# A change to a kernel

A Trainium2 kernel in raw Bass. Each change is traced through the code before it is run; then its result is given, and at the end why.

## The inputs

From the reference program:

~~~python
kernel_name = 'mk_decoder_preln_d2_seqx_r8_2d64e8'
~~~

The reference program's inputs, by name, type and shape:

~~~text
x: float32 [32, 64, 128]
ctx_512: float32 [32, 64, 64]
itok_BxS2xS_0_7: int32 [32, 64, 64]
L0_attn_wq: float32 [128, 128]
L0_attn_bq: float32 [128]
L0_attn_wk: float32 [128, 128]
L0_attn_bk: float32 [128]
L0_attn_wv: float32 [128, 128]
L0_attn_bv: float32 [128]
L0_attn_wo: float32 [128, 128]
L0_attn_bo: float32 [128]
L0_xattn_Wq: float32 [128, 1024]
L0_xattn_Wk: float32 [64, 1024]
L0_xattn_Wv: float32 [64, 1024]
L0_xattn_Wo: float32 [1024, 128]
L0_xattn_bo: float32 [128]
L0_ffn_W1: float32 [128, 32]
L0_ffn_b1: float32 [32]
L0_ffn_W2: float32 [32, 8]
L0_ffn_b2: float32 [8]
L0_ffn_Wa: float32 [8, 128, 512]
L0_ffn_Wb: float32 [8, 512, 128]
L1_attn_Wq: float32 [128, 128]
L1_attn_Wk: float32 [128, 128]
L1_attn_Wv: float32 [128, 128]
L1_attn_Wo: float32 [128, 128]
L1_attn_norm_w: float32 [16]
L1_xattn_proj_in: float32 [8, 256, 128]
L1_xattn_proj_out: float32 [8, 128, 256]
L1_ffn_Wr: float32 [128, 16]
L1_ffn_br: float32 [16]
L1_ffn_W1: float32 [16, 128, 512]
L1_ffn_W3: float32 [16, 128, 512]
L1_ffn_W2: float32 [16, 512, 128]
L1_ffn_gamma: float32 [16, 128]
L1_ffn_beta: float32 [16, 128]
~~~

## The kernel

This version passes the check below. Parts that the changes do not touch are left out, as marked.

~~~python
from contextlib import ExitStack
import numpy as np
import concourse.bass as bass
from concourse import mybir
from concourse.alu_op_type import AluOpType as ALU
ACT = mybir.ActivationFunctionType
AX = mybir.AxisListType
F32 = mybir.dt.float32
I32 = mybir.dt.int32
U32 = mybir.dt.uint32
F32R = mybir.dt.float32r
B, S, D = 32, 64, 128
P = 128
T = B * S // P
EPS = 1e-5
H0, DH0 = 16, 8
HX, DX = 16, 64
CD = 64
JX = HX * CD // P
# ... lines 20 to 24 left out
CAP = T * P
SPARE_ROW = E1 * CAP
IDLE = K1 * B * S
CONST_WIDTHS = [P, P + H0, H1, P, P, E1, SLOTS, E1, K1 * T, 1]
G = 4
GROUPS = T // G
WHOLE = -(-((GROUPS - 1) * G * P * K1 - E1 * (P - 1)) // P)
PIECE = 2
ANSWERS = 4
PIECES = T // PIECE
# ... lines 35 to 41 stand in the diff
        self.sem, self.unit, self.n = sem, unit, 0
    def on(self, instruction):
        instruction.then_inc(self.sem, self.unit)
        self.n += self.unit
        return self.n
class NormSemaphores:
    def __init__(self, sem, name):
        self.moments, self.root, self.normed = sem(f"{name}_moments"), sem(f"{name}_root"), sem(f"{name}_normed")
        self.turned, self.moved = sem(f"{name}_turned"), sem(f"{name}_moved")
class Norm:
    def __init__(self, sems, base, buffers, turn, h_of, hT_of, rounds=False):
        self.h, self.stat, self.mv, self.ve, self.rstd = buffers
        self.turn, self.h_of, self.hT_of, self.rounds = turn, h_of, hT_of, rounds
        self.moments, self.root = sems.moments, sems.root
        self.normed, self.turned, self.moved, self.base = sems.normed, sems.turned, sems.moved, base
def build(nc, a, out):
# ... lines 58 to 61 left out
    with ctx:
        def sem(name):
            return ctx.enter_context(nc.semaphore(name))
        def sb(name, shape, dt=F32, at=None):
            return (at or ctx).enter_context(nc.sbuf_tensor(name, shape, dt))
        def twice(name, shape, dt=F32, at=None):
            return [sb(f"{name}{u}", shape, dt, at) for u in range(2)]
        def row(src, parts=P):
            return src.rearrange("(o n) -> o n", o=1).to_broadcast([parts, src.shape[0]])
        PE, DVE, ACTE, POOL, SP = nc.tensor, nc.vector, nc.scalar, nc.gpsimd, nc.sync
        banks = ctx.enter_context(nc.psum_tensor("banks", [P, 8, 512], F32))
        bank = [banks[:, k, :] for k in range(8)]
        X = sb("X", [P, T, D])
        HT2 = sb("HT2", [P, 2, T * P])
        HT, HT_low = (HT2[:, k, :].rearrange("p (t n) -> p t n", t=T) for k in range(2))
        consts = sb("consts", [P, a["consts"].shape[1]])
        cut = iter(np.cumsum([0] + CONST_WIDTHS).tolist())
        ident, same_head0, head_of1, causal, before, ids, slot_start, first_rows, places_of, idle_place = (
            consts[:, c:c + w] for c, w in zip(cut, CONST_WIDTHS))
        neghalf = sb("neghalf", [P, H1])
        hT = twice("hT", [P, P])
        o_tok, oT = twice("o_tok", [P, D]), twice("oT", [P, P])
        norm_sets = [tuple(twice(f"{name}_{k}_", [P, w]) for name, w in (("h", D), ("stat", 6), ("mv", 2), ("ve", 1), ("rstd", 1)))
# ... lines 85 to 87 left out
        narrow_mem = sb("narrow_mem", [P, 2 * E0 * F0])
        wza = narrow_mem[:, 0:E0 * F0].rearrange("p (e f) -> p e f", e=E0)
        wzb = narrow_mem[:, E0 * F0:].rearrange("p (e c d) -> p e c d", e=E0, d=D)
        w2e = narrow_mem[:].rearrange("p (e d) -> p e d", d=D)
        wpi, wpo = sb("wpi", [P, EX, FX]), sb("wpo", [P, EX, CX, D])
        rw1, rw2, rb1, rb2 = sb("rw1", [P, R0]), sb("rw2", [R0, E0]), sb("rb1", [R0, 1]), sb("rb2", [B, E0])
        wqk1, wv1, wo1, nw1 = sb("wqk1", [P, 2, D]), sb("wv1", [P, D]), sb("wo1", [P, 2, D]), sb("nw1", [P, 1])
        wr, br = sb("wr", [P, E1]), sb("br", [P, E1])
        chosen, weight = sb("chosen", [P, T, S], I32), sb("weight", [P, T, CD])
        picked, gate = sb("picked", [P, G, S]), sb("gate", [P, T, EX])
        ghid = twice("ghid", [P, C0, G * P])
        wz = ExitStack()
        wza_high, wza_low = sb("wza_high", [P, E0 * F0], at=wz), sb("wza_low", [P, E0 * F0], at=wz)
# ... lines 101 to 107 stand in the diff
        w1a = ExitStack()
        wqT, wkT, wvT = (sb(n, [P, JX, P], at=w1a) for n in ("wqT", "wkT", "wvT"))
# ... lines 110 to 118 stand in the diff
        w3 = ExitStack()
        rh, zl, one = sb("rh", [R0, B], at=w3), sb("zl", [B, E0], at=w3), sb("one", [B, 1], at=w3)
        best, share0 = sb("best", [B, 8], at=w3), sb("share0", [B, K0, S], at=w3)
        best_at, best_atf, zone_start = sb("best_at", [B, 8], U32, at=w3), sb("best_atf", [B, 8], at=w3), sb("zone_start", [B, 8], at=w3)
        hots0, both0 = sb("hots0", [B, K0, E0], at=w3), sb("both0", [B, E0], at=w3)
        size0_i = sb("size0_i", [B, E0], I32, at=w3)
        size0, end0, ones0 = sb("size0", [B, E0], at=w3), sb("end0", [B, E0], at=w3), sb("ones0", [B, B], at=w3)
        half_at, halves, row_start = sb("half_at", [B, K0], at=w3), sb("halves", [B, 7, E1], at=w3), sb("row_start", [B, 1], at=w3)
        in_half = sb("in_half", [B, K0, 7 * E1], at=w3)
        zslot_row, zslot_zone = sb("zslot_row", [1, ZHALVES], U32, at=w3), sb("zslot_zone", [1, ZSLOTS], U32, at=w3)
        zslot_w = sb("zslot_w", [P, ZSLOTS], at=w3)
        zx = twice("zx", [P, 2, P], at=w3)
        zhid, zhidT = twice("zhid", [P, F0], at=w3), twice("zhidT", [P, C0, P], at=w3)
        zy, YT = twice("zy", [P, D], at=w3), sb("YT", [P, B * S], at=w3)
# ... lines 133 to 136 left out
        rows = twice("rows", [P, G, K1, D + 1])
# ... lines 138 to 141 left out
        best8, best8_at, best8_f = sb("best8", [P, T, 8]), sb("best8_at", [P, G, 8], U32), sb("best8_f", [P, K1, G])
        row_at = sb("row_at", [P, K1, G], U32)
        place = sb("place", [P, G, E1])
        shares = sb("shares", [P, K1, T])
# ... lines 146 to 154 left out
        kT, qT = twice("kT", [P, P], at=w4), twice("qT", [P, P], at=w4)
        v1 = [sb(f"v1_{u}", [P, H1, 2 * D1], at=w4) for u in range(3)]
# ... lines 157 to 164 left out
        rt1 = [m[:] for m in twice("rt1_", [P, H1], at=w4)]
# ... lines 166 to 170 left out
        xg, yn = twice("xg", [P, D + 1], at=w6), [sb(f"yn{u}", [P, D], at=w6) for u in range(ANSWERS)]
        places, answer_at = sb("places", [P, SLOTS], at=w6), [sb(f"answer_at{u}", [P, 1], U32, at=w6) for u in range(ANSWERS)]
        aside, gb = twice("aside", [P, 1], at=w6), twice("gb", [P, 2 * D], at=w6)
# ... lines 174 to 176 left out
        got = w13[:].rearrange("p k f -> p (k f)")[:, 0:T * K1 * D].rearrange("p (t k d) -> p t k d", k=K1, d=D)
        pe_end, dve_end, act_end, pool_end = sem("pe_end"), sem("dve_end"), sem("act_end"), sem("pool_end")
        first_ld, cx_ld, r_ld = Tally(sem("first_loaded"), 16), Tally(sem("cross_weights_loaded"), 16), Tally(sem("router_loaded"), 16)
        a_ld, t_ld = Tally(sem("causal_weights_loaded"), 16), Tally(sem("router1_loaded"), 16)
        zones_ld, ens_ld = Tally(sem("zone_weights_loaded"), 16), Tally(sem("ensemble_weights_loaded"), 16)
# ... lines 182 to 184 left out
        filled = Tally(sem("filled"))
        folded, fold_moved_v, fold_moved_a = sem("folded"), sem("fold_moved_by_vector"), sem("fold_moved_by_scalar")
        stream_norms, store_norms = NormSemaphores(sem, "stream_norm"), NormSemaphores(sem, "store_norm")
        n0 = Norm(stream_norms, 0, norm_sets[0], bank[0][:, 0:P], lambda n: norm_sets[0][0][n % 2][:], lambda n: hT[n % 2][:])
        n0_added = sem("n0_added")
# ... lines 190 to 197 stand in the diff
        summed, shared, p_turned, p_moved = (sem(n) for n in ("summed", "shared", "p_turned", "p_moved"))
        mixed, mix_moved, projectedx, streamedx = (sem(n) for n in ("mixed", "mix_moved", "projectedx", "streamedx"))
        wza_rounded, wza_lowered = sem("wza_rounded"), sem("wza_lowered")
        z_step, z_raised, z_hid, z_logits = Tally(sem("zone_step")), sem("zone_raised"), sem("zone_hid"), sem("zone_logits")
        z_tanh, pad_made, z_ranked, z_listed = sem("zone_tanh"), sem("pad_made"), sem("zone_ranked"), sem("zone_slots_listed")
# ... lines 203 to 206 left out
        n1 = Norm(stream_norms, 2 * T, norm_sets[0], bank[3][:, 3 * P:4 * P], lambda n: norm_sets[0][0][n % 2][:], lambda n: hT[n % 2][:])
        ne = Norm(store_norms, T, norm_sets[1], bank[7][:, 0:P], lambda n: norm_sets[1][0][n % 2][:], lambda n: HT[:, n, :], rounds=True)
# ... lines 209 to 218 left out
        r_rooted, r_turned, r_moved = sem("r_rooted"), sem("r_turned"), sem("r_moved")
# ... lines 220 to 228 left out
        def run(step, n, count=T):
            if 0 <= n < count:
                step(n)
# ... lines 232 to 236 left out
        def norm_moments(z, n):
            if n > 1:
                DVE.wait_ge(z.normed, z.base + n - 1)
                DVE.wait_ge(z.moments, 3 * (z.base + n - 1))
            DVE.bn_stats(z.stat[n % 2][:], X[:, n, :]).then_inc(z.moments, 1)
        def norm_gather(z, n):
            DVE.wait_ge(z.moments, 3 * (z.base + n) + 1)
            if n > 1:
                DVE.wait_ge(z.normed, z.base + n - 1)
            DVE.bn_aggr(z.mv[n % 2][:], z.stat[n % 2][:]).then_inc(z.moments, 1)
        def norm_invert(z, n):
            DVE.wait_ge(z.moments, 3 * (z.base + n) + 2)
            if n > 1:
                DVE.wait_ge(z.root, z.base + n - 1)
            DVE.tensor_scalar(z.ve[n % 2][:], z.mv[n % 2][:, 1:2], EPS, None, ALU.add).then_inc(z.moments, 1)
        def norm_root(z, n):
            POOL.wait_ge(z.moments, 3 * (z.base + n + 1))
            if n > 1:
                POOL.wait_ge(z.normed, z.base + n - 1)
            POOL.tensor_tensor(z.rstd[n % 2][:], z.ve[n % 2][:], neghalf[:, 0:1], ALU.pow).then_inc(z.root, 1)
        def norm_apply(z, n):
            DVE.wait_ge(z.root, z.base + n + 1)
            DVE.wait_ge(z.moments, 3 * (z.base + n + 1))
            if n > 1:
                DVE.wait_ge(z.turned, z.base + n - 1)
            DVE.tensor_scalar(z.h_of(n), X[:, n, :], z.mv[n % 2][:, 0:1], z.rstd[n % 2][:, 0:1],
                              ALU.subtract, ALU.mult).then_inc(z.normed, 1)
        def norm_turn(z, n):
            PE.wait_ge(z.normed, z.base + n + 1)
            if n > 0:
                PE.wait_ge(z.moved, z.base + n)
            PE.transpose(z.turn, z.h_of(n), ident).then_inc(z.turned, 1)
        def norm_move(z, n):
# ... lines 270 to 276 stand in the diff
            first_ld.on(SP.dma_start(wq0[:], a["L0_attn_wq"]))
            first_ld.on(SP.dma_start(wkv0[:, 0:D], a["L0_attn_wk"]))
            first_ld.on(SP.dma_start(wkv0[:, D:2 * D], a["L0_attn_wv"]))
        def scalar_first():
            first_ld.on(ACTE.dma_start(wo0[:], a["L0_attn_wo"]))
            first_ld.on(ACTE.dma_start(bq0[:], a["L0_attn_bq"].rearrange("(n o) -> n o", o=1)))
            first_ld.on(ACTE.dma_start(bkv0[:, 0:D], row(a["L0_attn_bk"])))
            first_ld.on(ACTE.dma_start(bkv0[:, D:2 * D], row(a["L0_attn_bv"])))
            first_ld.on(ACTE.dma_start(bo0[:], row(a["L0_attn_bo"])))
# ... lines 286 to 292 stand in the diff
        def sync_weights():
            cx_ld.on(SP.dma_start(wqT[:], a["L0_xattn_WqT"].rearrange("(j p) n -> p j n", p=P)))
# ... lines 295 to 304 stand in the diff
            r_ld.on(SP.dma_start(rb2[:], row(a["L0_ffn_b2"], B)))
            a_ld.on(SP.dma_start(wqk1[:, 0, :], a["L1_attn_WqT"]))
            a_ld.on(SP.dma_start(wqk1[:, 1, :], a["L1_attn_WkT"]))
            a_ld.on(SP.dma_start(wv1[:], a["L1_attn_WvT"]))
# ... lines 309 to 317 left out
            zones_ld.on(SP.dma_start(wza, a["L0_ffn_Wa"].rearrange("e d f -> d e f")))
            zones_ld.on(SP.dma_start(wzb.rearrange("p e c d -> p (e c) d"), a["L0_ffn_Wb"].rearrange("e (c p) d -> p (e c) d", p=P)))
            ens_ld.on(SP.dma_start(wpi[:], a["proj_inT"]))
            ens_ld.on(SP.dma_start(wpo[:].rearrange("p e c i -> p (e c) i"), a["proj_outT"].rearrange("e (c p) i -> p (e c) i", p=P)))
        def lin_project(n):
            u = n % 2
            PE.wait_ge(n0.moved, n0.base + n + 1)
# ... lines 325 to 327 left out
            PE.matmul(bank[1][:, 0:P], wq0[:], hT[u][:], start=True, stop=True).then_inc(q_made, 1)
            PE.matmul(bank[2][:, 0:2 * D], hT[u][:], wkv0[:], start=True, stop=True).then_inc(kv_made, 1)
        def lin_sums(n):
# ... lines 331 to 335 left out
            for b in range(2):
                rows_b = slice(b * S, b * S + S)
                PE.matmul((bank[3], bank[7])[b][:, 0:D + H0], kf[u][rows_b, :], kvb[u][rows_b, D:], start=True, stop=True).then_inc(sums_made, 1)
# ... lines 339 to 356 left out
        def tensor_linear():
            PE.wait_ge(filled.sem, filled.n)
            PE.wait_ge(first_ld.sem, first_ld.n)
            for m in range(T + 7):
# ... lines 361 to 407 left out
        def lin_stream(n):
            DVE.wait_ge(projected0, n + 1)
            DVE.wait_ge(n0_added, n + 1)
            DVE.tensor_tensor(X[:, n, :], X[:, n, :], bank[6][:, 0:P], ALU.add).then_inc(streamed0, 1)
# ... lines 412 to 415 left out
        def vector_linear():
            DVE.wait_ge(filled.sem, filled.n)
            DVE.wait_ge(first_ld.sem, first_ld.n)
            for m in range(T + 7):
                run(lin_norm_apply, m - 1)
                run(lambda n: norm_moments(n0, n), m)
                run(lin_mask, m - 4)
                run(lambda n: norm_gather(n0, n), m)
                run(lin_guard, m - 5)
                run(lambda n: norm_invert(n0, n), m)
# ... lines 426 to 431 left out
        def lin_norm_move(n):
            if n > 1:
                ACTE.wait_ge(kv_made, n - 1)
            norm_move(n0, n)
        def lin_turn_move(n):
# ... lines 437 to 439 left out
            ACTE.activation(oT[n % 2][:], bank[5][:, 0:P], ACT.Copy).then_inc(o_moved0, 1)
        def lin_exps(n):
# ... lines 442 to 445 left out
            ACTE.activation(q_exps[u][:], bank[1][:, 0:P], ACT.Exp, bias=bq0[:, 0:1]).then_inc(parts_made, 1)
            ACTE.activation(q_pos[u][:], bank[1][:, 0:P], ACT.Relu, bias=bq0[:, 0:1]).then_inc(parts_made, 1)
            ACTE.wait_ge(biased, n + 1)
            ACTE.activation(k_exps[u][:], kvb[u][:, 0:D], ACT.Exp).then_inc(parts_made, 1)
            ACTE.activation(k_pos[u][:], kvb[u][:, 0:D], ACT.Relu).then_inc(parts_made, 1)
        def scalar_linear():
            ACTE.wait_ge(filled.sem, filled.n)
            ACTE.wait_ge(first_ld.sem, first_ld.n)
            ACTE.preload_act_table(ACT.Exp)
            for m in range(T + 7):
# ... lines 456 to 459 left out
        def lin_add(n):
            POOL.wait_ge(n0.normed, n0.base + n + 1)
            POOL.tensor_tensor(X[:, n, :], X[:, n, :], bo0[:], ALU.add).then_inc(n0_added, 1)
        def pool_linear():
            POOL.wait_ge(filled.sem, filled.n)
            POOL.wait_ge(first_ld.sem, first_ld.n)
            for m in range(T + 7):
                run(lin_add, m - 1)
                run(lambda n: norm_root(n0, n), m)
            POOL.drain().then_inc(pool_end, 1)
# ... lines 470 to 500 stand in the diff
        def cross_score(n):
            u = n % 2
            PE.wait_ge(q_moved, 2 * n + 2)
# ... lines 504 to 520 stand in the diff
                m.then_inc(p_turned, 1)
        def cross_mix(n):
            u = n % 2
# ... lines 524 to 567 stand in the diff
                                  ALU.subtract).then_inc(shifted, 1)
# ... lines 569 to 575 stand in the diff
                DVE.tensor_reduce(tot[u][:, heads], pr[u][:, heads, :], AX.X, ALU.add).then_inc(summed, 1)
                DVE.wait_ge(summed, 4 * n + 2 * k + 1)
                DVE.reciprocal(tot[u][:, heads], tot[u][:, heads]).then_inc(summed, 1)
# ... lines 579 to 585 stand in the diff
            norm_apply(nx, n)
        def zone_norm_apply(n):
# ... lines 588 to 660 stand in the diff
            POOL.tensor_tensor(X[:, n, :], X[:, n, :], box[:], ALU.add).then_inc(nx_added, 1)
        def zone_add(n):
            POOL.wait_ge(nz.normed, nz.base + n + 1)
            POOL.tensor_tensor(X[:, n, :], X[:, n, :], norm_sets[1][0][n % 2][:], ALU.add).then_inc(nz_added, 1)
# ... lines 665 to 671 stand in the diff
        def zone_remainder(n):
            part = slice(n * ZONE_PART, (n + 1) * ZONE_PART)
            POOL.wait_ge(wza_rounded, n + 1)
# ... lines 675 to 709 stand in the diff
        def zone_numbers(engine, kind, table, first, count, last):
            _, values = nc.values_load_multi_w_load_instructions(
                table[0:1, first:first + count], [kind], min_val=0, max_val=last,
                skip_runtime_bounds_check_because="the tables are kept within these bounds where they are made")
            return values
        def zone_widen(n, zone):
            x, x_low = (zx[n % 2][:, k, :].bitcast(F32R) for k in range(2))
            w, w_low = (m[:, bass.ds(zone, F0)].bitcast(F32R) for m in (wza_high, wza_low))
# ... lines 718 to 730 left out
        def zone_narrow(n, zone):
# ... lines 732 to 734 left out
            for c in range(C0):
                m = PE.matmul(bank[4 + n % 2][:, 0:D], zhidT[n % 2][:, c, :], narrow_mem[:, bass.ds(zone + (E0 * F0 + c * D), D)],
# ... lines 737 to 761 left out
        def tensor_zones():
# ... lines 763 to 765 left out
            PE.wait_ge(zones_ld.sem, zones_ld.n)
# ... lines 767 to 786 left out
        def zone_move(n):
# ... lines 788 to 790 left out
            ACTE.activation(zhidT[n % 2][:], bank[2 + n % 2][:].rearrange("p (c n) -> p c n", c=C0), ACT.Copy).then_inc(z_moved, 1)
        def zone_weigh(n):
# ... lines 793 to 795 left out
            ACTE.activation(zy[n % 2][:], bank[4 + n % 2][:, 0:D], ACT.Copy, scale=zslot_w[:, n:n + 1]).then_inc(z_weighed, 1)
        def scalar_zones():
# ... lines 798 to 800 left out
            ACTE.activation(rh[:], bank[6][0:R0, 0:B], ACT.Tanh, bias=rb1[:, 0:1], scale=1.0 / S).then_inc(z_tanh, 1)
            ACTE.wait_ge(z_step.sem, z_at["shifted"])
            ACTE.activation(best[:, 0:K0], best[:, 0:K0], ACT.Exp).then_inc(z_raised, 1)
# ... lines 804 to 811 left out
        def vector_zone_routes():
            z = z_step
            first3 = slice(0, K0)
            DVE.wait_ge(filled.sem, filled.n)
# ... lines 816 to 834 left out
            z.on(DVE.tensor_reduce(both0[:], hots0[:].rearrange("b k e -> b e k"), AX.X, ALU.add))
            z_at["counted"] = z.n
            z.on(DVE.tensor_scalar(best[:, first3], best[:, first3], one[:, 0:1], None, ALU.subtract))
            z_at["shifted"] = z.n
# ... lines 839 to 854 left out
            z.on(DVE.tensor_reduce(half_at[:], hots0[:], AX.X, ALU.add))
            DVE.wait_ge(z_raised, 1)
            z.on(DVE.tensor_reduce(one[:], best[:, first3], AX.X, ALU.add))
# ... lines 858 to 870 left out
        def zone_add_up(n, rows_at):
            DVE.wait_ge(z_y_turned, n + 1)
            for g in range(2):
                if n > 0 or g > 0:
                    DVE.wait_ge(z_added, 2 * n + g)
                there = bass.ds(rows_at[g], S)
                DVE.tensor_tensor(YT[:, there], YT[:, there], bank[6 + n % 2][:, g * S:(g + 1) * S], ALU.add).then_inc(z_added, 1)
        def gate_make(g, e, n):
            tiles = slice(g * G, (g + 1) * G)
# ... lines 880 to 884 left out
            DVE.tensor_reduce(gate[:, tiles, e:e + 1], picked[:], AX.X, ALU.add).then_inc(gate_step, 1)
        def vector_zones():
# ... lines 887 to 889 left out
            DVE.wait_ge(filled.sem, filled.n)
# ... lines 891 to 898 left out
            for g in range(GROUPS):
                tiles = slice(g * G, (g + 1) * G)
                DVE.wait_ge(z_back, g + 1)
                DVE.tensor_tensor(X[:, tiles, :], X[:, tiles, :], bank[g][:].rearrange("p (t d) -> p t d", t=G), ALU.add).then_inc(z_streamed, 1)
# ... lines 903 to 909 left out
        def pool_zones():
            ends(POOL, 3)
            filled.on(POOL.memset(pad_row[:], 0.0))
            filled.on(POOL.memset(YT[:], 0.0))
# ... lines 914 to 936 left out
        ENS_FROM = 2 * G + ENS_LAG - 1
# ... lines 938 to 941 left out
        def chunk(b):
            return slice(b * S, (b + 1) * S)
# ... lines 944 to 955 left out
        def through(tick):
            return max(0, min(T, (tick - ENS_LAG + 1) // 2))
# ... lines 958 to 961 left out
        def causal_project(n):
            u = n % 2
            PE.wait_ge(n1.moved, n1.base + n + 1)
            PE.matmul(bank[3][:, 0:P], wqk1[:, 0, :], hT[u][:], start=True, stop=True)
            PE.matmul(bank[3][:, P:2 * P], wqk1[:, 1, :], hT[u][:], start=True, stop=True)
            PE.matmul(bank[3][:, 2 * P:3 * P], hT[u][:], wv1[:], start=True, stop=True).then_inc(qkv_made, 1)
# ... lines 968 to 1004 left out
        def causal_out(n):
            PE.wait_ge(divided1, n + 1)
            PE.wait_ge(rooted1, min(n + 2, T))
            for r in range(2):
                m = PE.matmul(out1, on1[n % 2][:, r].rearrange("p b i -> p (b i)"), wo1[:, r, :], start=(r == 0), stop=(r == 1))
            m.then_inc(projected1, 1)
# ... lines 1011 to 1017 stand in the diff
                    PE.wait_ge(r_step.sem, r_at[g - 1, "chosen"])
                elif g > 1:
                    PE.wait_ge(r_step.sem, r_at[g - 2, "placed"])
            if n > 0:
                PE.wait_ge(ne_lowered, n)
            norm_turn(ne, n)
        def ens_widen(g, e, n):
            if e == 0:
                PE.wait_ge(ne.moved, ne.base + G * (g + 1))
                PE.wait_ge(ne_lowered, G * (g + 1))
            if n == 0:
                PE.wait_ge(wpi_lowered, T)
            for c in range(CX):
                if n > 0:
                    PE.wait_ge(e_raised, CX * (n - 1) + c + 1)
                f, tiles = slice(c * P, (c + 1) * P), slice(g * G, (g + 1) * G)
                PE.matmul(ups[:, c, :], wpi_high[:, e, f].bitcast(F32R), HT[:, tiles, :].bitcast(F32R), start=True, stop=False)
                PE.matmul(ups[:, c, :], wpi_low[:, e, f].bitcast(F32R), HT[:, tiles, :].bitcast(F32R), start=False, stop=False)
# ... lines 1036 to 1045 left out
        def route_turn(g, half, tick):
            if g > 0:
                PE.wait_ge(r_scored, g)
            if g < 2:
# ... lines 1050 to 1052 left out
                if half:
                    PE.wait_ge(r_moved, 2 * g + half)
            else:
                PE.wait_ge(streamed1, T)
            for t in (2 * half, 2 * half + 1) if g < 2 else range(G):
# ... lines 1058 to 1060 left out
        def route_score(g, tick):
            PE.wait_ge(ne_lowered, through(tick))
            PE.wait_ge(r_moved, moves_of[g] + (2 if g < 2 else 1))
# ... lines 1064 to 1073 left out
        def tensor_layer():
            ends(PE, 4)
            PE.wait_ge(a_ld.sem, a_ld.n)
            PE.wait_ge(filled.sem, filled.n)
# ... lines 1078 to 1082 left out
            for k in range(TICKS):
# ... lines 1084 to 1100 left out
                tile_at(k, ENS_LAG, ens_turn)
# ... lines 1102 to 1105 left out
        def ens_moments(n):
            DVE.wait_ge(streamed1, n + 1)
            norm_moments(ne, n)
            norm_gather(ne, n)
            norm_invert(ne, n)
        def causal_moments(n):
            norm_moments(n1, n)
            norm_gather(n1, n)
            norm_invert(n1, n)
# ... lines 1115 to 1130 left out
        def causal_stream(n):
            DVE.wait_ge(projected1, n + 1)
            DVE.tensor_tensor(X[:, n, :], X[:, n, :], out1, ALU.add).then_inc(streamed1, 1)
        def ens_lower(n):
            DVE.wait_ge(ne.moved, ne.base + n + 1)
            DVE.tensor_tensor(HT_low[:, n, :].bitcast(F32R), ne.turn, HT[:, n, :], ALU.subtract).then_inc(ne_lowered, 1)
        def ens_stream(g, e, n):
# ... lines 1138 to 1141 left out
            for j in range(G):
                t = g * G + j
                DVE.scalar_tensor_tensor(out=X[:, t, :], in0=narrows[:, j * P:(j + 1) * P], scalar=gate[:, t, e:e + 1], in1=X[:, t, :],
                                         op0=ALU.mult, op1=ALU.add).then_inc(e_streamed, 1)
        def route_begin(g):
# ... lines 1147 to 1150 left out
            for t in range(G):
                z.on(DVE.bn_stats(stat4[:, t, :], X[:, g * G + t, :]))
# ... lines 1153 to 1158 left out
        def route_apply(g):
# ... lines 1160 to 1164 left out
            for t in range(G):
                z.on(DVE.tensor_scalar(rows[g % 2][:, t, 0, 0:D], X[:, g * G + t, :], mv4[:, t, 0:1], rstd4[:, t:t + 1],
# ... lines 1167 to 1191 left out
        def route_place(g):
# ... lines 1193 to 1199 left out
            for k in range(K1):
                DVE.wait_ge(z.sem, z.n - K1 + 1)
                z.on(DVE.tensor_reduce(rk[:, k, :], hots[k][:], AX.X, ALU.add))
# ... lines 1203 to 1208 left out
        def vector_slots(first, count):
# ... lines 1210 to 1233 left out
            z.on(DVE.tensor_reduce(slot_ef[:, 0:count], past, AX.X, ALU.add))
# ... lines 1235 to 1239 left out
            z.on(DVE.tensor_reduce(slot_ef[:, 0:count], past, AX.X, ALU.add))
# ... lines 1241 to 1257 left out
        def vector_layer():
# ... lines 1259 to 1262 left out
            DVE.wait_ge(filled.sem, filled.n)
# ... lines 1264 to 1299 left out
        def causal_project_move(n):
# ... lines 1301 to 1305 left out
            ACTE.activation(qT[u][:], bank[3][:, 0:P], ACT.Copy).then_inc(qkv_moved, 1)
            ACTE.activation(kT[u][:], bank[3][:, P:2 * P], ACT.Copy).then_inc(qkv_moved, 1)
            if n > 2:
                ACTE.wait_ge(mixed1, n - 2)
            ACTE.activation(v1[n % 3][:, :, 0:D1], bank[3][:, 2 * P:3 * P].rearrange("p (h d) -> p h d", h=H1), ACT.Copy).then_inc(qkv_moved, 1)
        def causal_square(n):
# ... lines 1312 to 1315 left out
            ACTE.activation(o1[n % 2].rearrange("p r b i -> p b r i"), mixes1.rearrange("p b (r i) -> p b r i", r=2), ACT.Copy).then_inc(taken1, 1)
# ... lines 1317 to 1321 left out
        def causal_root(n):
# ... lines 1323 to 1325 left out
            ACTE.activation(rt1[n % 2], sums1, ACT.Sqrt, scale=EPS, bias=eps_col).then_inc(rooted1, 1)
        wpi_f, wpi_hf, wpi_lf = (w[:].rearrange("p e f -> p (e f)") for w in (wpi, wpi_high, wpi_low))
        def ens_round(n):
            part = slice(n * ENS_PART, (n + 1) * ENS_PART)
            ACTE.activation(wpi_hf[:, part].bitcast(F32R), wpi_f[:, part], ACT.Copy).then_inc(wpi_rounded, 1)
# ... lines 1331 to 1336 left out
        def route_move(g, half=0):
            ACTE.wait_ge(r_turned, moves_of[g] + half + 1)
# ... lines 1339 to 1342 left out
            ACTE.activation(hT4[:, tiles, :], turned.rearrange("p (t n) -> p t n", n=P), ACT.Copy).then_inc(r_moved, 1)
        def route_copy(g):
# ... lines 1345 to 1347 left out
            ACTE.activation(rows[g % 2][:, :, 1, 0:D], rows[g % 2][:, :, 0, 0:D], ACT.Copy).then_inc(r_copied, 1)
        def scalar_layer():
# ... lines 1350 to 1352 left out
            ACTE.wait_ge(filled.sem, filled.n)
# ... lines 1354 to 1379 left out
        def ens_remainder(n):
            part = slice(n * ENS_PART, (n + 1) * ENS_PART)
            POOL.wait_ge(wpi_rounded, n + 1)
            POOL.tensor_tensor(wpi_lf[:, part].bitcast(F32R), wpi_f[:, part], wpi_hf[:, part], ALU.subtract).then_inc(wpi_lowered, 1)
# ... lines 1384 to 1446 left out
        def slot_widen(n, e):
# ... lines 1448 to 1451 left out
            PE.matmul(bank[2 * u][:], hT[u][:], w13[:, 0, bass.ds(e, F1)], start=True, stop=True).then_inc(gate_up, 1)
            PE.matmul(bank[2 * u + 1][:], hT[u][:], w13[:, 1, bass.ds(e, F1)], start=True, stop=True).then_inc(value_up, 1)
# ... lines 1454 to 1488 left out
        def slot_x_move(n):
# ... lines 1490 to 1492 left out
            ACTE.activation(hT[n % 2][:], bank[2 * (n % 2)][:, 0:P], ACT.Copy).then_inc(x_moved, 1)
# ... lines 1494 to 1500 left out
        def slot_hidden_move(n):
# ... lines 1502 to 1504 left out
            ACTE.activation(prodT[n % 2], bank[4][:].rearrange("p (c n) -> p c n", c=C1), ACT.Copy).then_inc(h_moved, 1)
# ... lines 1506 to 1634 left out
        def scalar_answers():
            ACTE.wait_ge(r_step.sem, r_at["apart"])
            ACTE.activation(shares[:, 1, :], shares[:, 1, :], ACT.Exp).then_inc(r_raised, 1)
# ... lines 1638 to 1709 left out
~~~

## The check

Each version is built for the chip and then run in the instruction-level simulator with its race detector on. The run must end, and the outputs must be finite and agree with the reference within bounds. A version can fail by a data race, a semaphore race, a deadlock, NaN or inf, wrong values, a read of memory that it has not written, or a refusal by the build. The simulator fills memory that was never written with NaN and refuses most reads of bytes that still belong to an earlier tile.

## Change 1, to the kernel above

~~~diff
--- before.py
+++ after.py
@@ -35,7 +35,7 @@
 ZSLOTS = (K0 * B + E0) // 2
 ZHALVES = 2 * ZSLOTS
 C0, CX, C1 = F0 // P, FX // P, F1 // P
-ZONE_LAG, ENS_LAG = 5, 9
+ENS_LAG = 9
 ZONE_PART, ENS_PART = E0 * F0 // T, EX * FX // T
 class Tally:
     def __init__(self, sem, unit=1):
@@ -101,7 +101,7 @@
         w1 = ExitStack()
         wq0, wkv0, wo0 = sb("wq0", [P, D], at=w1), sb("wkv0", [P, 2 * D], at=w1), sb("wo0", [P, D], at=w1)
         bq0, bkv0, bo0 = sb("bq0", [P, 1], at=w1), sb("bkv0", [P, 2 * D], at=w1), sb("bo0", [P, D], at=w1)
-        wqk, wvo, box = sb("wqk", [P, JX, P], at=w1), sb("wvo", [P, JX, D], at=w1), sb("box", [P, D], at=w1)
+        wqk, wvo, box = sb("wqk", [P, JX, P], at=w1), sb("wvo", [P, 2, JX, D], at=w1), sb("box", [P, D], at=w1)
         q_exps, q_pos, qf, k_exps, k_pos, kf = (twice(n, [P, P], at=w1) for n in ("q_exps", "q_pos", "qf", "k_exps", "k_pos", "kf"))
         kvb, kvsum = twice("kvb", [P, 2 * D + H0], at=w1), twice("kvsum", [P, 2, D + H0], at=w1)
         den = twice("den", [P, H0], at=w1)
@@ -110,9 +110,10 @@
         wox = sb("wox", [P, JX, D], at=w1a)
         w1a.close()
         w2 = ExitStack()
-        qx, prT, ov = (twice(n, [P, JX, P], at=w2) for n in ("qx", "prT", "ov"))
+        qx, prT = (twice(n, [P, JX, P], at=w2) for n in ("qx", "prT"))
+        ov = twice("ov", [P, 2, JX, S], at=w2)
         pr = twice("pr", [P, HX, S], at=w2)
-        ctxT, ctxd = twice("ctxT", [P, 2, P], at=w2), twice("ctxd", [P, 2, P], at=w2)
+        ctxT, ctxd = twice("ctxT", [P, 2, S], at=w2), twice("ctxd", [P, 2, CD], at=w2)
         top, tot = twice("top", [P, HX], at=w2), twice("tot", [P, HX], at=w2)
         w2.close()
         w1.close()
@@ -190,8 +191,8 @@
         q_made, kv_made, parts_made, biased = (sem(n) for n in ("q_made", "kv_made", "map_parts_made", "kv_biased"))
         mapped, sums_made, sums_masked, applied, divided0 = (sem(n) for n in ("mapped", "sums_made", "sums_masked", "applied", "divided0"))
         o_turned0, o_moved0, projected0, streamed0 = (sem(n) for n in ("o_turned0", "o_moved0", "projected0", "streamed0"))
-        nx = Norm(stream_norms, T, norm_sets[0], bank[6][:, 0:P], lambda n: norm_sets[0][0][n % 2][:], lambda n: hT[n % 2][:])
-        nz = Norm(store_norms, 0, norm_sets[1], bank[6][:, P:2 * P], lambda n: norm_sets[1][0][n % 2][:], lambda n: HT[:, n, :], rounds=True)
+        nx = Norm(stream_norms, T, norm_sets[0], bank[0][:, 0:P], lambda n: norm_sets[0][0][n % 2][:], lambda n: hT[n % 2][:])
+        nz = Norm(store_norms, 0, norm_sets[1], bank[1][:, 0:P], lambda n: norm_sets[1][0][n % 2][:], lambda n: HT[:, n, :], rounds=True)
         nx_added, nz_added, nz_lowered, nz_pooled = sem("nx_added"), sem("nz_added"), sem("nz_lowered"), sem("nz_pooled")
         keys_in, vals_in = [sem(f"keys_in{u}") for u in range(2)], [sem(f"vals_in{u}") for u in range(2)]
         queried, q_moved, scored, shifted, raised = (sem(n) for n in ("queried", "q_moved", "scored", "shifted", "raised"))
@@ -270,7 +271,7 @@
             ACTE.wait_ge(z.turned, z.base + n + 1)
             dst = z.hT_of(n)
             ACTE.activation(dst.bitcast(F32R) if z.rounds else dst, z.turn, ACT.Copy).then_inc(z.moved, 1)
-        zeroed = 4
+        zeroed = 2
         def sync_first():
             first_ld.on(SP.dma_start(X[:], a["x"].rearrange("b s d -> (b s) d").rearrange("(t p) d -> p t d", p=P)))
             first_ld.on(SP.dma_start(consts[:], a["consts"]))
@@ -286,7 +287,6 @@
         def pool_first():
             filled.on(POOL.memset(neghalf[:], -0.5))
             filled.on(POOL.memset(wkT[:], 0.0))
-            filled.on(POOL.memset(wvT[:], 0.0))
             filled.on(POOL.memset(wo1[:], 0.0))
             for u in range(2):
                 filled.on(POOL.memset(kvb[u][:, 2 * D:], 1.0))
@@ -295,10 +295,11 @@
             cx_ld.on(SP.dma_start(wox[:], a["L0_xattn_Wo"].rearrange("(j p) n -> p j n", p=P)))
             cx_ld.on(SP.dma_start(box[:], row(a["L0_xattn_bo"])))
             SP.wait_ge(filled.sem, zeroed)
-            for w, name in ((wkT, "L0_xattn_WkT"), (wvT, "L0_xattn_WvT")):
-                src = a[name].rearrange("(j g p) n -> g p j n", g=2, p=DX)
-                for g in range(2):
-                    cx_ld.on(SP.dma_start(w[g * DX:(g + 1) * DX, :, g * CD:(g + 1) * CD], src[g]))
+            keys, values = (a[name].rearrange("(j g p) n -> g p j n", g=2, p=DX) for name in ("L0_xattn_WkT", "L0_xattn_WvT"))
+            for g in range(2):
+                cx_ld.on(SP.dma_start(wkT[g * DX:(g + 1) * DX, :, g * CD:(g + 1) * CD], keys[g]))
+                for copy in range(2):
+                    cx_ld.on(SP.dma_start(wvT[g * DX:(g + 1) * DX, :, copy * CD:(copy + 1) * CD], values[g]))
             r_ld.on(SP.dma_start(rw1[:], a["L0_ffn_W1"]))
             r_ld.on(SP.dma_start(rw2[:], a["L0_ffn_W2"]))
             r_ld.on(SP.dma_start(rb1[:], a["L0_ffn_b1"].rearrange("(n o) -> n o", o=1)))
@@ -470,31 +471,51 @@
         def tensor_fold():
             ends(PE, 1)
             PE.wait_ge(cx_ld.sem, cx_ld.n)
-            for j in range(JX):
-                quarter = slice((j % 4) * P, (j % 4 + 1) * P)
-                PE.matmul(bank[j // 4][:, quarter], wqT[:, j, :], wkT[:, j, :], start=True, stop=True)
-                PE.matmul(bank[2 + j // 4][:, quarter], wvT[:, j, :], wox[:, j, :], start=True, stop=True).then_inc(folded, 1)
+            for k in range(2):
+                for j in range(4 * k, 4 * k + 4):
+                    m = PE.matmul(bank[k][:, j % 4 * P:(j % 4 + 1) * P], wqT[:, j, :], wkT[:, j, :], start=True, stop=True)
+                m.then_inc(folded, 1)
+            for k in range(2):
+                for j in range(4 * k, 4 * k + 4):
+                    for g in range(2):
+                        half = slice(g * DX, (g + 1) * DX)
+                        m = PE.matmul(bank[2 + 2 * g + k][:, j % 4 * P:(j % 4 + 1) * P], wvT[half, j, :], wox[half, j, :], start=True, stop=True)
+                m.then_inc(folded, 1)
             PE.drain().then_inc(pe_end, 1)
         def vector_fold():
             ends(DVE, 1)
-            DVE.wait_ge(folded, JX)
+            cross_moments(0)
             for k in range(2):
+                DVE.wait_ge(folded, k + 1)
                 DVE.tensor_copy(wqk[:, 4 * k:4 * k + 4, :], bank[k][:].rearrange("p (j n) -> p j n", j=4)).then_inc(fold_moved_v, 1)
+            DVE.wait_ge(folded, 4)
+            DVE.tensor_copy(wvo[:, 1, 4:8, :], bank[5][:].rearrange("p (j n) -> p j n", j=4)).then_inc(fold_moved_v, 1)
             DVE.drain().then_inc(dve_end, 1)
         def scalar_fold():
             ends(ACTE, 1)
-            ACTE.wait_ge(folded, JX)
-            for k in range(2):
-                ACTE.activation(wvo[:, 4 * k:4 * k + 4, :], bank[2 + k][:].rearrange("p (j n) -> p j n", j=4), ACT.Copy).then_inc(fold_moved_a, 1)
+            for g, k in ((0, 0), (1, 0), (0, 1)):
+                ACTE.wait_ge(folded, 3 + k)
+                ACTE.activation(wvo[:, g, 4 * k:4 * k + 4, :], bank[2 + 2 * g + k][:].rearrange("p (j n) -> p j n", j=4),
+                                ACT.Copy).then_inc(fold_moved_a, 1)
             ACTE.drain().then_inc(act_end, 1)
         def pool_fold():
             ends(POOL, 1)
+            norm_root(nx, 0)
             POOL.drain().then_inc(pool_end, 1)
+        out_sums = [bank[7][:, 0:D], bank[6][:, 0:D]]
+        QUERY, SCORE, MIX, OUT, ZTURN = 1, 2, 3, 4, 5
+        def half_of(b, g):
+            k = (b + g) % 2
+            return slice(k * S, (k + 1) * S)
         def cross_query(n):
-            PE.wait_ge(nx.moved, nx.base + n + 1)
-            if n > 0:
-                PE.wait_ge(q_moved, 2 * n)
             for k in range(2):
+                if k == 0:
+                    PE.wait_ge(nx.moved, nx.base + n + 1)
+                elif n >= ZTURN - QUERY:
+                    PE.wait_ge(nz_lowered, n + QUERY - ZTURN + 1)
+                    PE.wait_ge(nz_pooled, n + QUERY - ZTURN + 1)
+                if n > 0:
+                    PE.wait_ge(q_moved, 2 * n - 1 + k)
                 for j in range(4):
                     m = PE.matmul(bank[k][:, j * P:(j + 1) * P], wqk[:, 4 * k + j, :], hT[n % 2][:], start=True, stop=True)
                 m.then_inc(queried, 1)
@@ -504,17 +525,18 @@
             PE.wait_ge(keys_in[u], (n // 2 + 1) * 32)
             if n > 0:
                 PE.wait_ge(shifted, 4 * n)
+            for j in range(JX):
+                for b in range(2):
+                    for g in range(2):
+                        rows_b, half = slice(b * S, (b + 1) * S), slice(g * CD, (g + 1) * CD)
+                        m = PE.matmul(bank[2 + g][rows_b, j * S:(j + 1) * S], qx[u][half, j, rows_b], ctxT[u][half, b, :],
+                                      start=True, stop=True)
+            m.then_inc(scored, 1)
+        def cross_turn(n):
+            PE.wait_ge(shared, 2 * n + 2)
+            if n > 0:
+                PE.wait_ge(mix_moved, 2 * n)
             for k in range(2):
-                for j in range(4):
-                    for b in range(2):
-                        m = PE.matmul(bank[2 + k][b * S:(b + 1) * S, j * P:(j + 1) * P],
-                                      qx[u][:, 4 * k + j, b * S:(b + 1) * S], ctxT[u][:, b, :], start=True, stop=True)
-                m.then_inc(scored, 1)
-        def cross_turn(n):
-            for k in range(2):
-                PE.wait_ge(shared, 2 * n + k + 1)
-                if n > 0:
-                    PE.wait_ge(mix_moved, 2 * n)
                 for j in range(4 * k, 4 * k + 4):
                     m = PE.transpose(bank[4 + k][:, (j % 4) * P:(j % 4 + 1) * P],
                                      pr[n % 2][:, 2 * j:2 * j + 2, :].rearrange("p h m -> p (h m)"), ident)
@@ -524,44 +546,50 @@
             PE.wait_ge(p_moved, 2 * n + 2)
             PE.wait_ge(vals_in[u], (n // 2 + 1) * 32)
             for b in range(2):
-                PE.matmul(bank[4 + b][:], ctxd[u][:, b, :], prT[u][:, :, b * S:(b + 1) * S], start=True, stop=True).then_inc(mixed, 1)
+                for g in range(2):
+                    half, there = slice(g * S, (g + 1) * S), half_of(b, g)
+                    m = PE.matmul(bank[4 + g][there, :], ctxd[u][half, b, :], prT[u][half, :, b * S:(b + 1) * S], start=True, stop=True)
+            m.then_inc(mixed, 1)
         def cross_out(n):
             PE.wait_ge(mix_moved, 2 * n + 2)
             if n > 0:
-                PE.wait_ge(streamedx, n)
+                PE.wait_ge(streamedx, 2 * n)
             for j in range(JX):
-                m = PE.matmul(bank[7][:, 0:D], ov[n % 2][:, j, :], wvo[:, j, :], start=(j == 0), stop=(j == JX - 1))
+                for b in range(2):
+                    for g in range(2):
+                        half = half_of(b, g)
+                        m = PE.matmul(out_sums[(b + g) % 2][b * S:(b + 1) * S, :], ov[n % 2][half, g, j, :], wvo[half, g, j, :],
+                                      start=(j == 0), stop=(j == JX - 1))
             m.then_inc(projectedx, 1)
         def cross_norm_turn(n):
-            if n >= ZONE_LAG:
-                PE.wait_ge(nz_lowered, n - ZONE_LAG + 1)
-                PE.wait_ge(nz_pooled, n - ZONE_LAG + 1)
+            if n > 0:
+                PE.wait_ge(q_moved, 2 * n - 1)
             norm_turn(nx, n)
         def zone_norm_turn(n):
-            PE.wait_ge(nx.moved, nx.base + min(n + ZONE_LAG, T))
+            PE.wait_ge(q_moved, 2 * min(n + ZTURN - QUERY, T))
             if n > 0:
                 PE.wait_ge(nz_lowered, n)
                 PE.wait_ge(nz_pooled, n)
             norm_turn(nz, n)
         def tensor_cross():
             ends(PE, 2)
-            for m in range(T + ZONE_LAG):
-                run(cross_turn, m - 3)
-                run(cross_norm_turn, m - 1)
-                run(zone_norm_turn, m - ZONE_LAG)
-                run(cross_score, m - 2)
-                run(cross_mix, m - 3)
-                run(cross_query, m - 1)
-                run(cross_out, m - 3)
+            for m in range(T + ZTURN):
+                run(cross_score, m - SCORE)
+                run(cross_out, m - OUT)
+                run(cross_norm_turn, m - QUERY)
+                run(zone_norm_turn, m - ZTURN)
+                run(cross_turn, m - MIX)
+                run(cross_query, m - QUERY)
+                run(cross_mix, m - MIX)
             PE.drain().then_inc(pe_end, 1)
         def cross_shift(n):
             u = n % 2
+            DVE.wait_ge(scored, n + 1)
+            if n > 1:
+                DVE.wait_ge(p_turned, 2 * n - 2)
             for k in range(2):
-                heads = slice(8 * k, 8 * k + 8)
+                heads = slice(k, HX, 2)
                 s = bank[2 + k][:].rearrange("p (h m) -> p h m", h=8)
-                DVE.wait_ge(scored, 2 * n + k + 1)
-                if n > 1:
-                    DVE.wait_ge(p_turned, 2 * n - 2)
                 DVE.tensor_reduce(top[u][:, heads], s, AX.X, ALU.max).then_inc(shifted, 1)
                 DVE.wait_ge(shifted, 4 * n + 2 * k + 1)
                 DVE.tensor_tensor(pr[u][:, heads, :], s, top[u][:, heads].unsqueeze(2).to_broadcast([P, 8, S]),
@@ -569,7 +597,7 @@
         def cross_share(n):
             u = n % 2
             for k in range(2):
-                heads = slice(8 * k, 8 * k + 8)
+                heads = slice(k, HX, 2)
                 DVE.wait_ge(raised, 2 * n + k + 1)
                 if n > 1:
                     DVE.wait_ge(shared, 2 * n - 2)
@@ -579,7 +607,13 @@
         def cross_stream(n):
             DVE.wait_ge(projectedx, n + 1)
             DVE.wait_ge(nx_added, n + 1)
-            DVE.tensor_tensor(X[:, n, :], X[:, n, :], bank[7][:, 0:D], ALU.add).then_inc(streamedx, 1)
+            DVE.tensor_tensor(X[:, n, :], X[:, n, :], out_sums[0], ALU.add).then_inc(streamedx, 1)
+            DVE.wait_ge(streamedx, 2 * n + 1)
+            DVE.tensor_tensor(X[:, n, :], X[:, n, :], out_sums[1], ALU.add).then_inc(streamedx, 1)
+        def cross_moments(n):
+            norm_moments(nx, n)
+            norm_gather(nx, n)
+            norm_invert(nx, n)
         def cross_norm_apply(n):
             if n > 1:
                 DVE.wait_ge(nx_added, n - 1)
@@ -588,73 +622,70 @@
             if n > 1:
                 DVE.wait_ge(nz_added, n - 1)
             norm_apply(nz, n)
-        def zone_norm_moments(n):
-            DVE.wait_ge(streamedx, n + 1)
+        def zone_moments(n):
+            DVE.wait_ge(streamedx, 2 * n + 2)
             norm_moments(nz, n)
+            norm_gather(nz, n)
+            norm_invert(nz, n)
         def zone_lower(n):
             DVE.wait_ge(nz.moved, nz.base + n + 1)
             DVE.tensor_tensor(HT_low[:, n, :].bitcast(F32R), nz.turn, HT[:, n, :], ALU.subtract).then_inc(nz_lowered, 1)
             DVE.tensor_reduce(pooled[:, 2 * n:2 * n + 2], nz.turn.rearrange("p (b n) -> p b n", b=2), AX.X, ALU.add).then_inc(nz_pooled, 1)
-        def zone_round(n):
-            part = slice(n * ZONE_PART, (n + 1) * ZONE_PART)
-            DVE.tensor_copy(wza_high[:, part].bitcast(F32R), narrow_mem[:, part]).then_inc(wza_rounded, 1)
         def vector_cross():
             ends(DVE, 2)
-            DVE.wait_ge(zones_ld.sem, zones_ld.n)
-            for m in range(T + ZONE_LAG):
-                run(cross_norm_apply, m - 1)
-                run(zone_norm_apply, m - ZONE_LAG)
-                run(lambda n: norm_moments(nx, n), m)
-                run(zone_norm_moments, m - 4)
-                run(lambda n: norm_gather(nx, n), m)
-                run(lambda n: norm_gather(nz, n), m - 4)
-                run(lambda n: norm_invert(nx, n), m)
-                run(lambda n: norm_invert(nz, n), m - 4)
-                run(cross_shift, m - 2)
-                run(cross_share, m - 2)
-                run(zone_lower, m - ZONE_LAG)
-                run(zone_round, m)
-                run(cross_stream, m - 3)
+            for m in range(T + ZTURN):
+                run(cross_shift, m - SCORE)
+                run(zone_lower, m - ZTURN)
+                run(cross_stream, m - OUT)
+                run(zone_moments, m - OUT)
+                run(cross_share, m - SCORE)
+                run(zone_norm_apply, m - OUT)
+                run(cross_norm_apply, m)
+                run(cross_moments, m + 1)
             DVE.drain().then_inc(dve_end, 1)
         def cross_norm_move(n):
             if n > 1:
                 ACTE.wait_ge(queried, 2 * n - 2)
             norm_move(nx, n)
-        def cross_raise(n):
-            for k in range(2):
-                heads = slice(8 * k, 8 * k + 8)
-                ACTE.wait_ge(shifted, 4 * n + 2 * k + 2)
-                ACTE.activation(pr[n % 2][:, heads, :], pr[n % 2][:, heads, :], ACT.Exp, scale=DX ** -0.5).then_inc(raised, 1)
+        def cross_raise(n, k):
+            heads = slice(k, HX, 2)
+            ACTE.wait_ge(shifted, 4 * n + 2 * k + 2)
+            ACTE.activation(pr[n % 2][:, heads, :], pr[n % 2][:, heads, :], ACT.Exp, scale=DX ** -0.5).then_inc(raised, 1)
         def cross_turn_move(n):
             for k in range(2):
                 ACTE.wait_ge(p_turned, 2 * n + k + 1)
                 if n > 1:
-                    ACTE.wait_ge(mixed, 2 * n - 2)
+                    ACTE.wait_ge(mixed, n - 1)
                 ACTE.activation(prT[n % 2][:, 4 * k:4 * k + 4, :], bank[4 + k][:].rearrange("p (j n) -> p j n", j=4),
                                 ACT.Copy).then_inc(p_moved, 1)
         def cross_mix_move(n):
-            for b in range(2):
-                ACTE.wait_ge(mixed, 2 * n + b + 1)
-                if n > 1:
-                    ACTE.wait_ge(projectedx, n - 1)
-                ACTE.activation(ov[n % 2][:, :, b * S:(b + 1) * S], bank[4 + b][:].rearrange("p (j n) -> p j n", j=JX),
-                                ACT.Copy).then_inc(mix_moved, 1)
+            ACTE.wait_ge(mixed, n + 1)
+            if n > 1:
+                ACTE.wait_ge(projectedx, n - 1)
+            for g in range(2):
+                ACTE.activation(ov[n % 2][:, g, :, :], bank[4 + g][:].rearrange("p (j n) -> p j n", j=JX), ACT.Copy).then_inc(mix_moved, 1)
         def cross_query_move(n):
             for k in range(2):
                 ACTE.wait_ge(queried, 2 * n + k + 1)
                 if n > 1:
-                    ACTE.wait_ge(scored, 2 * n - 2)
+                    ACTE.wait_ge(scored, n - 1)
                 ACTE.activation(qx[n % 2][:, 4 * k:4 * k + 4, :], bank[k][:].rearrange("p (j n) -> p j n", j=4),
                                 ACT.Copy).then_inc(q_moved, 1)
+        def zone_round(n):
+            part = slice(n * ZONE_PART, (n + 1) * ZONE_PART)
+            ACTE.activation(wza_high[:, part].bitcast(F32R), narrow_mem[:, part], ACT.Copy).then_inc(wza_rounded, 1)
         def scalar_cross():
             ends(ACTE, 2)
-            for m in range(T + ZONE_LAG):
-                run(cross_turn_move, m - 3)
-                run(cross_norm_move, m - 1)
-                run(lambda n: norm_move(nz, n), m - ZONE_LAG)
-                run(cross_raise, m - 2)
-                run(cross_mix_move, m - 3)
-                run(cross_query_move, m - 1)
+            ACTE.wait_ge(zones_ld.sem, zones_ld.n)
+            for m in range(T + ZTURN):
+                run(lambda n: cross_raise(n, 0), m - SCORE)
+                run(cross_norm_move, m - QUERY)
+                run(lambda n: norm_move(nz, n), m - ZTURN)
+                run(lambda n: cross_raise(n, 1), m - SCORE)
+                run(cross_turn_move, m - MIX)
+                run(cross_query_move, m - QUERY)
+                run(cross_mix_move, m - MIX)
+                run(zone_round, m)
             ACTE.drain().then_inc(act_end, 1)
         def cross_add(n):
             POOL.wait_ge(nx.normed, nx.base + n + 1)
@@ -665,7 +696,7 @@
         def cross_weigh(n):
             u = n % 2
             for k in range(2):
-                heads = slice(8 * k, 8 * k + 8)
+                heads = slice(k, HX, 2)
                 POOL.wait_ge(summed, 4 * n + 2 * k + 2)
                 POOL.tensor_tensor(pr[u][:, heads, :], pr[u][:, heads, :],
                                    tot[u][:, heads].unsqueeze(2).to_broadcast([P, 8, S]), ALU.mult).then_inc(shared, 1)
@@ -675,35 +706,30 @@
             POOL.tensor_tensor(wza_low[:, part].bitcast(F32R), narrow_mem[:, part], wza_high[:, part], ALU.subtract).then_inc(wza_lowered, 1)
         def pool_cross():
             ends(POOL, 2)
-            for u in range(2):
-                filled.on(POOL.memset(ctxT[u][:], 0.0))
-                filled.on(POOL.memset(ctxd[u][:], 0.0))
-            POOL.wait_ge(zones_ld.sem, zones_ld.n)
-            for m in range(T + ZONE_LAG):
-                run(cross_add, m - 1)
-                run(zone_add, m - ZONE_LAG)
-                run(lambda n: norm_root(nx, n), m)
-                run(lambda n: norm_root(nz, n), m - 4)
-                run(cross_weigh, m - 2)
-                run(zone_remainder, m)
+            for m in range(T + ZTURN):
+                run(lambda n: norm_root(nz, n), m - OUT)
+                run(cross_weigh, m - SCORE)
+                run(zone_add, m - OUT)
+                run(cross_add, m)
+                run(zone_remainder, m - 1)
+                run(lambda n: norm_root(nx, n), m + 1)
             POOL.drain().then_inc(pool_end, 1)
         def keys_load(n):
             u = n % 2
             if n > 1:
-                SP.wait_ge(scored, 2 * n - 2)
+                SP.wait_ge(scored, n - 1)
             for g in range(2):
                 d = slice(g * S, (g + 1) * S)
-                SP.dma_start(ctxT[u][d, :, d], a["ctxT"][2 * n:2 * n + 2].rearrange("b c m -> c b m")).then_inc(keys_in[u], 16)
+                SP.dma_start(ctxT[u][d, :, :], a["ctxT"][2 * n:2 * n + 2].rearrange("b c m -> c b m")).then_inc(keys_in[u], 16)
         def values_load(n):
             u = n % 2
             if n > 1:
-                SP.wait_ge(mixed, 2 * n - 2)
+                SP.wait_ge(mixed, n - 1)
             for g in range(2):
                 d = slice(g * S, (g + 1) * S)
-                SP.dma_start(ctxd[u][d, :, d], a["ctx_512"][2 * n:2 * n + 2].rearrange("b m c -> m b c")).then_inc(vals_in[u], 16)
+                SP.dma_start(ctxd[u][d, :, :], a["ctx_512"][2 * n:2 * n + 2].rearrange("b m c -> m b c")).then_inc(vals_in[u], 16)
         def sync_cross():
             ends(SP, 2)
-            SP.wait_ge(filled.sem, filled.n)
             for m in range(T + 2):
                 run(keys_load, m)
                 run(values_load, m - 2)
@@ -1011,7 +1037,9 @@
         def ens_turn(n):
             g, e = divmod(2 * n + ENS_LAG - ENS_FROM, EX)
             if g > 0:
-                PE.wait_ge(r_moved, 2 * (g - 1) + (e > 2) + (e >= 3))
+                moves = 2 * (g - 1) + (2 if e > 2 else 0)
+                if moves:
+                    PE.wait_ge(r_moved, moves)
                 if e > 6:
                     PE.wait_ge(r_step.sem, r_at[g - 1, "placed"])
                 elif e > 4:
~~~

### Trace

1. Hunks in order.
- Constants: `ZONE_LAG` goes.
- `wvo` doubles to `[P, 2, JX, D]`. `ov` is reshaped. `ctxT` and `ctxd` halve.
- `nx.turn` moves to bank 0 and `nz.turn` to bank 1.
- `zeroed` goes from 4 to 2, and the memset of `wvT` goes.
- `wvT` is loaded in two copies.
- Fold: banks 0 to 5, new counts of `folded`, first norm moments and root moved in.
- Cross phase: score, turn, mix and out use half-row matmuls, with banks 6 and 7 for sums. Counts of `scored`, `mixed` and `streamedx` change, and all four compute queues are reordered.
- `zone_round` moves to ScalarE. Loads lose their zero fill.
- `ens_turn`: the wait count is rewritten.

2. Space. `wvo` adds 8·128·4 = 4096 bytes in w1. `ctxT` and `ctxd` together drop 2048 bytes in w2. `ov` stays at 2·8·64·4 = 4096 bytes per buffer. The total cannot be formed from the printed lines, and the growth is small.

3. Is `wvT` fully written without a memset? For g in 0, 1 and copy in 0, 1 the DMAs fill rows g·64 to g·64+63 and columns copy·64 to copy·64+63. That is all four blocks for every j, so it is complete. `wkT` keeps its memset and gets only its diagonal blocks.

4. The count `zeroed`. `pool_first` before the change: `neghalf` 1, `wkT` 2, `wvT` 3, `wo1` 4, and `SP.wait_ge(filled.sem, zeroed)` with 4 covered exactly these. After the change: `neghalf` 1, `wkT` 2, `wo1` 3, and the wait is for 2. It covers `wkT`, so the key loads are ordered. It does not cover `filled.on(POOL.memset(wo1[:], 0.0))`. Does a DMA write `wo1` behind this wait? `wo1` is a weight, multiplied as `wo1[:, r, :]` in `causal_out`, so it must be loaded. The printed `sync_weights` loads its siblings `wqk1` and `wv1`, then lines 309 to 317 are left out, and no printed line loads `wo1`. The load most likely stands there, after a wait that used to be 4 and is now 2. With no other wait on `filled`, the memset and the DMA write overlapping bytes unordered. SP and Pool are separate queues, and the Trainium skill's architecture overview says that engines synchronize only through semaphores. Whether the hidden lines hold a further wait is not shown.

5. Fold. PE increments `folded` at 1 and 2 for banks 0 and 1, at 3 after banks 2 and 4 (k=0), and at 4 after banks 3 and 5 (k=1). ScalarE waits `3 + k` for (0,0), (1,0), (0,1), thus banks 2, 4, 3. VectorE waits 1, 2, 4 for banks 0, 1, 5. Each reader has its bank complete. Row tiles: half g goes to banks 2+2g+k, so no bank sees both row tiles. The early `cross_moments(0)` brings moments to 51, which `norm_root(nx, 0)` waits for with base 16; `norm_sets` lie outside w1.

6. Row tiles in the cross phase. The Trainium skill's page on PSUM warns that two TensorE writes from different row tiles into one bank and quadrant collide. Score: rows half g go to bank 2+g. Mix: rows half g go to bank 4+g, output half (b+g)%2. Out: (b,g) = (0,0) reads rows 0-63 into bank 7; (1,1) reads rows 0-63 into bank 7; (0,1) and (1,0) read rows 64-127 into bank 6. Each bank keeps one row tile. The two accumulation groups in a bank lie on rows 0-63 and 64-127, separate quadrants, so neither `start` clears the other. The full-row transposes in banks 4 and 5 are separated from mix by `p_moved` 2n+2.

7. Indices. Score puts head 2j+g at bank 2+g, column block j; `slice(k, HX, 2)` takes the same eight heads. The transpose of heads 2j, 2j+1 puts head g on rows g·64, matching `ctxd` rows of half g. `ov[half, g, j, :]` and `wvo[half, g, j, :]` share the c index on either half. The values agree.

8. Bank 0 and bank 1 sharing. `cross_norm_turn(n)` waits `q_moved` 2n−1, the k=0 move of n−1. `zone_norm_turn(0)` at m=5 waits 8, query 3 moved at m=4. Query n=4, k=1 waits `nz_lowered` and `nz_pooled` 1, both from zone 0 in the same trip m=5. For n=15 it waits 12, from zone 11 at m=16. Closed by these waits.

9. Does trip m=5 deadlock? PE runs score 3, out 1, norm turn 4, zone turn 0, turn 2, query 4, mix 2. Score needs query move 3 from m=4. Out needs mix move 1 from m=4 and `streamedx` 2 from tile 0. DVE shift 3 follows score; ScalarE raises half 0, moves norm 4 and zone 0; DVE lower 0 follows; stream 1 needs out 1. Zone moments 1 precede share 3, as Pool's zone root 1 precedes weigh 3. Query 4 k=1 then proceeds, and mix 2 needs turn move 2, behind raise 3, already allowed. At m=0 DVE apply 0 uses the root from the fold; Pool roots 1 after moments 1. At m=20, out 16 and above are skipped by `run`, and zone turn 15 waits `q_moved` 32. No cycle appears.

10. Buffer reuse: `qx` waits `scored` n−1, `prT` `mixed` n−1, `ov` `projectedx` n−1, `pr` `p_turned` 2n−2, and the loads wait n−1. With one increment per tile each names tile n−2. `streamedx` gives two per tile; out waits 2n and zone moments 2n+2.

11. `zone_round` waits for `zones_ld` on ScalarE; Pool's remainder waits `wza_rounded` n+1, so dropping Pool's own load wait leaves it covered. In `ens_turn`, (e>2)+(e>=3) is 0 or 2 for integer e, the same value; only a wait for 0 disappears.

12. Weighing. The cross-phase rebuild closes on its waits. The open place is step 4: one memset was removed but the count fell by two, leaving the zeroing of `wo1` outside the wait before SP's weight loads. The forecast is a data race on `wo1`, resting on its load standing behind that wait; a separate wait in the hidden lines would remove it.

Verdict before the run: it fails with a data race (chance of passing: 30 in 100).

### Result

The version failed with a data race.

~~~text
RaceCondition: Single-core race (core 0)
WRITE(wo1) without proper synchronization with prior op WRITE(wo1) which is Pool instruction #7, but this WRITE is only synchronized with Pool instructions through #6. The current op is SDMA packets on HWDGE queue of SP (qSPDynamicHW) engines 0,1,2,3,4,5,6,7,8,9,10,11,12,13,14,15 (#21 on engine 0).
Prior Instruction I-61 :  PL Memset out=[dt.float32@wo1_set:[[256, 128], [1, 256]]] mode=Const constant=0  update:S[filled]++1
Current Instruction I-81 :  SP DMACopy out=[dt.float32@wo1_set:[[256, 16], [1, 128]]] in=[dt.float32@in_L1_attn_WoT_set:[[128, 16], [1, 128]]] queue=qSPDynamicHW mode=Copy oob_is_err=True cce_op=AluOpType.bypass single_packet=False ant_dge_precooked=True  update:S[causal_weights_loaded]+=16
~~~

## Trying a fix

Step 4 found this fault. The message names Pool instruction #7, the memset of `wo1` (I-61), and the SP load of `in_L1_attn_WoT` (I-81), synchronized only through #6. The memset is the third increment of `filled`; `zeroed = 2` stops at the second, `wkT`, so the count has to be 3.

~~~diff
--- before.py
+++ after.py
@@ -272,5 +272,5 @@
             dst = z.hT_of(n)
             ACTE.activation(dst.bitcast(F32R) if z.rounds else dst, z.turn, ACT.Copy).then_inc(z.moved, 1)
-        zeroed = 2
+        zeroed = 3
         def sync_first():
             first_ld.on(SP.dma_start(X[:], a["x"].rearrange("b s d -> (b s) d").rearrange("(t p) d -> p t d", p=P)))
~~~

With 3, `SP.wait_ge(filled.sem, zeroed)` covers `neghalf`, `wkT` and `wo1`, so the reported pair is ordered. Pool makes these increments without waiting for SP, so no deadlock arises. The remaining risk is a second fault in the rebuilt cross phase or the fold, which this early race hid: the reuse of banks 0 and 1, the half-row matmuls, or memory shared with `w1a`. The printed waits there appear to close, so passing is more likely than not. Chance of passing: 72 in 100.

The patched version passed the check.

The pass confirms that the missing wait for the `wo1` memset was the only fault the check meets in the change, on the input drawn; it was not run on a chip. The patch cures the fault: SP waits for exactly the two memsets its loads overwrite, and for `neghalf` before them. It gives up only the chance for the loads behind the wait to start before the `wo1` memset ends. No other place needs mending in the printed lines.

## Why change 1 failed

Before the change, `SP.wait_ge(filled.sem, zeroed)` with 4 covered every memset up to `wo1`. The rule that decides the case is in the message: two writes of the same bytes need an order.

The Trainium skill's architecture overview supports it for the chip: engines run in parallel and synchronize only through semaphores. A late memset could there replace loaded weights with zeros. How often the timing would allow that is not run.

The trace in hindsight. The forecast of the trace was right, and step 4 decided it. That step rested on a load among the left-out lines, called likely; the message shows that the load exists and that no hidden wait covers it. Step 10 is false in one phrase: "With one increment per tile each names tile n−2" includes `p_turned`, which `cross_turn` increments twice per tile; its 2n−2 still names tile n−2. Step 1 is false in one word: it lists turn among the half-row matmuls, but `cross_turn` still uses full-row transposes with `ident`, as step 6 says. The patched version keeps the fold and cross phase unchanged, so it settles in the simulator the doubts closed in steps 3 and 5 to 11, such as `wvT` without a memset.

To carry over. When a memset is removed from a sequence counted by one semaphore, renumber the remaining increments and check every later read or write that relies on a hard-coded wait, including those of buffers the change does not otherwise touch.
